# A change to a kernel

A Trainium2 kernel in raw Bass. Each change is traced through the code before it is run; then its result is given, and at the end why.

## The inputs

The reference program's inputs, by name, type and shape:

~~~text
x: float32 [2, 1024, 256]
ctx_768: float32 [2, 77, 192]
L0_attn_Wq: float32 [256, 256]
L0_attn_Wk: float32 [256, 256]
L0_attn_Wv: float32 [256, 256]
L0_attn_Wo: float32 [256, 256]
L0_attn_last_k_init: float32 [63, 16, 16]
L0_attn_last_v_init: float32 [63, 16, 16]
L0_xattn_w_q: float32 [256, 1024]
L0_xattn_w_k: float32 [192, 1024]
L0_xattn_w_v: float32 [192, 1024]
L0_xattn_w_out: float32 [1024, 256]
L0_xattn_b_out: float32 [256]
L0_ffn_shared_w1: float32 [256, 1024]
L0_ffn_shared_b1: float32 [1024]
L0_ffn_shared_w2: float32 [1024, 256]
L0_ffn_shared_b2: float32 [256]
L0_ffn_router_w: float32 [256, 8]
L0_ffn_router_b: float32 [8]
L0_ffn_exp_w1: float32 [8, 256, 1024]
L0_ffn_exp_b1: float32 [8, 1024]
L0_ffn_exp_w2: float32 [8, 1024, 256]
L0_ffn_exp_b2: float32 [8, 256]
~~~

## The kernel

This version passes the check below. Parts that the changes do not touch are left out, as marked.

~~~python
import numpy as np
import concourse.bass as bass
from concourse import mybir
from concourse.alu_op_type import AluOpType as ALU
ACT = mybir.ActivationFunctionType
AX = mybir.AxisListType
F32 = mybir.dt.float32
F32R = mybir.dt.float32r
BF16 = mybir.dt.bfloat16
I32 = mybir.dt.int32
U32 = mybir.dt.uint32
P = 128
# ... lines 13 to 17 left out
        self.nc, self.at, self.end = nc, start, end
    def place(self, name, shape, dtype):
        size = int(np.prod(shape[1:])) * (2 if dtype == BF16 else 4)
        t = self.nc.alloc_sbuf_tensor_at(name, shape, dtype, offset=self.at)
        self.at += (size + 63) // 64 * 64
        assert self.at <= self.end, (name, self.at, self.end)
        return t
def sweep(eng, base, pairs, body, stages=3, beside=(), behind=(), begin=0):
# ... lines 26 to 37 left out
def decoder_layer(nc, x, ctx, wq, wk, wv, wo, last_k, last_v, xq, xk, xv, xo, xb,
                  sw1, sb1, sw2, sb2, rw, rb, ew1, eb1, ew2, eb2, out):
    B, L, D = x.shape
    TOK = B * L
    NT = TOK // P
# ... lines 43 to 45 left out
    DC = D // P
    CK, CD = ctx.shape[1:]
# ... lines 48 to 50 left out
    XD = XA // XH
    HP = XA // P
    FL = XH * CK
    FC = -(-FL // P)
# ... lines 55 to 68 stand in the diff
    xf = x.rearrange("b l d -> (b l) d").rearrange("(t p) d -> p t d", p=P)
    of = out.rearrange("b l d -> (b l) d").rearrange("(t p) d -> p t d", p=P)
    base = (nc.sbuf_base + 63) // 64 * 64
    top = nc.sbuf_usable_end
    keep = Region(nc, base, base + 24 * 1024)
    X = keep.place("X", [P, NT, D], F32)
    ident = keep.place("ident", [P, P], F32)
    identb = keep.place("identb", [P, P], BF16)
    ones = keep.place("ones", [P, P], BF16)
    before = keep.place("before", [P, P], BF16)
# ... lines 79 to 82 left out
    shared_b1 = keep.place("shared_b1", [P, KF], F32)
# ... lines 84 to 86 left out
    stats2 = Region(nc, keep.at - 64, keep.at).place("stats2", [P, 16], F32)
    r1 = keep.at
# ... lines 89 to 93 left out
    WN = 2 * KF * D
    GT = 2
    GN = GT * P
    GROUPS = NT // GT
    FRONT = 2
    BURST = 4
# ... lines 100 to 106 stand in the diff
    Al = reg.place("Al", [P, B, DC, FL], F32R)
    VWh = reg.place("VWh", [P, B, FC, D], F32R)
    VWl = reg.place("VWl", [P, B, FC, D], F32R)
    reg = Region(nc, r3, top)
# ... lines 111 to 115 left out
    r3s = reg.at
# ... lines 117 to 120 left out
    r3x = reg.at
# ... lines 122 to 143 left out
    reg = Region(nc, r1, r2)
# ... lines 145 to 151 left out
    reg = Region(nc, r2, r3)
# ... lines 153 to 155 left out
    reg = Region(nc, r3, top)
# ... lines 157 to 160 left out
    XN3c = reg.place("XN3c", [P, D], F32)
    logits = reg.place("logits", [P, NT, E], F32)
    best = reg.place("best", [P, NT, 8], F32)
# ... lines 164 to 171 stand in the diff
    den2 = reg.place("den2", [P, 2, XH], F32)
    besti = reg.place("besti", [P, 8], U32)
    hot = reg.place("hot", [P, 2, E], F32)
# ... lines 175 to 177 left out
    iota8 = reg.place("iota8", [P, E], F32)
    sel = reg.place("sel", [P, E], BF16)
    cum = [reg.place(f"cum{i}", [P, E], BF16) for i in range(2)]
# ... lines 181 to 188 stand in the diff
    pth = reg.place("pth", [P, FC, P], F32R)
    ptl = reg.place("ptl", [P, FC, P], F32R)
    x3t = reg.place("x3t", [P, DC, P], F32)
    stats3 = reg.place("stats3", [P, 16], F32)
    shared_b2 = reg.place("shared_b2", [P, D], F32)
    reg = Region(nc, reg.at, top)
    gxh = reg.place("gxh", [P, DC, GN], F32R)
    gxl = reg.place("gxl", [P, DC, GN], F32R)
# ... lines 197 to 207 stand in the diff
    reg = Region(nc, r1 + 4 * WN + 8 * WN, r3)
    ya = reg.place("ya", [P, NT, D], F32)
    yb = reg.place("yb", [P, NT, D], F32)
    PQ = [nc.alloc_psum_tensor(f"PQ{i}", [P, 2, 512], F32) for i in range(4)]
# ... lines 212 to 214 left out
    rank_ps, total_ps = PQ[3][:, 1, 512 - 2 * E:512 - E], PQ[3][:, 1, D:D + E]
    sems = {}
    def sem(name):
        sems[name] = nc.alloc_semaphore(name)
        return sems[name]
    def split_product(pe, o, left, right, start, stop):
        (lh, ll), (rh, rl) = left, right
        pe.matmul(o, lh, rh, start=start, stop=False)
        pe.matmul(o, lh, rl, start=False, stop=False)
        return pe.matmul(o, ll, rh, start=False, stop=stop)
    passed = sem("passed")
    def pass_waits(eng):
        eng.sem_inc(passed, 1)
    ld = {n: sem("ld_" + n) for n in ("x", "x2", "w4", "ctx", "last", "lastv", "xq", "xk", "xv", "xo",
                                      "small", "biases")}
    made = sem("made")
    ident_made, last_made = sem("ident_made"), sem("last_made")
    made_steps = sem("made_steps")
    kv_made = sem("kv_made")
    p_pe, p_act, p_dve = sem("p_pe"), sem("p_act"), sem("p_dve")
    rows_made, owner_made = sem("rows_made"), sem("owner_made")
    ks_hi, ks_lo, ks_dup = sem("ks_hi"), sem("ks_lo"), sem("ks_dup")
    a_names = ("ln", "xn", "xT", "xh", "xl", "q", "k", "vq", "hq", "lq", "hk", "lk", "v", "v0", "vp", "S", "max", "exp", "rq", "nrm", "tr", "ev0", "ev1", "pv", "of0", "of", "oh", "ol", "op", "x1")
    a = {n: sem("a_" + n) for n in a_names}
    a_k0 = sem("a_k0")
    q_out, k_out = sem("q_out"), sem("k_out")
    q_in, k_in = [sem(f"q_in{u}") for u in range(2)], [sem(f"k_in{u}") for u in range(2)]
    c_names = ("ln", "xn", "xT", "xh", "xl", "S", "max", "exp", "rd", "nrm", "pT", "ph", "pl", "o",
               "x2", "ln3", "xn3", "x3c", "x3T", "x3", "lg", "lgc", "wh", "wl", "b2",
               "sel", "rk", "dst")
    c = {n: sem("c_" + n) for n in c_names}
    rt, rt_act, rt_pe, rt_idx, rt_done = (sem(n) for n in ("rt", "rt_act", "rt_pe", "rt_idx", "rt_done"))
    gt, vw_biased = sem("gt"), sem("vw_biased")
# ... lines 248 to 259 stand in the diff
    C = CREDIT
    block_ctx = nc.Block()
    block = block_ctx.__enter__()
# ... lines 263 to 270 left out
    first_x = PQ[0][:, 0, 0:D]
# ... lines 272 to 275 left out
    def _(sp):
# ... lines 277 to 294 left out
        def queries_in(t):
# ... lines 296 to 301 left out
            for c, part in enumerate((0, 0, 1)):
                for e in range(2):
                    rows = slice(c * PR + e * DH, c * PR + (e + 1) * DH)
                    sp.dma_start(Q[u][rows, :, :, e, :].rearrange("r h b n -> r (h b) n").bitcast(F32),
                                 turned_q[p, e * DH:(e + 1) * DH, part, :, :, u, :].rearrange("r h b n -> r (h b) n")).then_inc(q_in[u], 16)
        def keys_in(t):
# ... lines 308 to 313 left out
            for c, part in enumerate((0, 1, 0)):
                sp.dma_start(K[c * PR:(c + 1) * PR, :, 2 * u:2 * u + 2, :].rearrange("p h b n -> p h (b n)").bitcast(F32),
                             turned_k[p, part, :, :, u * P:(u + 1) * P].rearrange("h r n -> r h n")).then_inc(k_in[u], 16)
# ... lines 317 to 324 left out
        sp.dma_start(raw[:, DC * FF:].rearrange("p (c n) -> p c n", c=KF),
# ... lines 326 to 334 left out
        slot_tiles = slots.rearrange("(t p) d -> t p d", p=P)
        def clear(t, n):
            sp.dma_start(slot_tiles[bass.ds(t, n)].rearrange("t p d -> p t d"),
                         zeros[:, :].unsqueeze(1).broadcast_to([P, n, D])).then_inc(zeroed, 16)
        sp.wait_ge(a["x1"], C + NT)
        sp.dma_start(shared_b2[:, :], sb2.rearrange("(o n) -> o n", o=1).broadcast_to([P, D])).then_inc(ld["biases"], 16)
        with sp.Fori(0, NT) as t:
# ... lines 342 to 373 stand in the diff
            sp.dma_start(of[:, t, :], X[:, t, :]).then_inc(g_done, 16)
        sp.wait_ge(g_done, 16 * NT)
    def sweep_self_attention(body):
# ... lines 377 to 383 left out
    def _(pool):
        pool.memset(ident[:, :], 0.0).then_inc(ident_made, 1)
        pool.wait_ge(ident_made, 1)
        pool.affine_select(out=ident[:, :], in_=ident[:, :], compare_op=ALU.not_equal, fill=1.0,
                           base=0, pattern=[[-1, P]], channel_multiplier=1).then_inc(ident_made, 1)
# ... lines 389 to 407 left out
        did(pool.affine_select(out=identb[:, :], in_=identb[:, :], compare_op=ALU.not_equal, fill=1.0,
                               base=0, pattern=[[-1, P]], channel_multiplier=1))
        did(pool.affine_select(out=before[:, :], in_=before[:, :], compare_op=ALU.is_gt, fill=0.0,
                               base=0, pattern=[[1, P]], channel_multiplier=-1))
        for n, base in ((0, 0), (2, -HB)):
            own, prev = window[:, n, :, 0, :], window[:, n, :, 1, :]
            did(pool.affine_select(out=own, in_=own, compare_op=ALU.is_ge, fill=MASKED, base=base,
                                   pattern=[[0, 4], [-1, HB]], channel_multiplier=1))
            did(pool.affine_select(out=prev, in_=prev, compare_op=ALU.is_ge, fill=MASKED, base=-1 - base,
                                   pattern=[[0, 4], [1, HB]], channel_multiplier=-1))
# ... lines 418 to 420 left out
        for half in range(2):
            did(pool.tensor_copy(window[:, 1, :, half, :], window[:, 0, :, 1 - half, :]))
        pool.wait_ge(made_steps, steps)
        pool.affine_select(out=rows16[:, :], in_=rows16[:, :], compare_op=ALU.is_ge, fill=0.0, base=0,
                           pattern=[[-32, 4]], channel_multiplier=1).then_inc(rows_made, 1)
        pool.wait_ge(rows_made, 1)
        pool.affine_select(out=rows16[:, :], in_=rows16[:, :], compare_op=ALU.is_ge, fill=0.0, base=15,
                           pattern=[[32, 4]], channel_multiplier=-1).then_inc(rows_made, 1)
# ... lines 429 to 443 left out
        def normalize(n):
            t, s = n // 4, n % 4
            pool.wait_ge(a["rq"], C + n + 1)
            pool.tensor_tensor(prob[s][:, :, :], prob[s][:, :, :],
                               rden[:, t % 2, 4 * s:4 * s + 4].unsqueeze(2).broadcast_to([P, 4, P]), ALU.mult).then_inc(a["nrm"], 1)
# ... lines 449 to 483 left out
                normalize(4 * t + 2)
        sweep_self_attention(self_attention)
        pool.iota(iota8[:, :], pattern=[[1, E]], base=0, channel_multiplier=0,
# ... lines 487 to 493 stand in the diff
            high, low = wts[:, place, 0, cols], wts[:, place, 1, cols]
            pool.tensor_copy(high, raw[:, cols]).then_inc(w_high, 1)
            pool.wait_ge(w_high, highs)
            pool.tensor_tensor(low, raw[:, cols], high.bitcast(F32), ALU.subtract).then_inc(done, 1)
        def load_half(e, half):
            if half == 0:
                pool.dma_start(raw[:, 0:DC * FF].rearrange("p (c f) -> p c f", c=DC),
                               ew1[e].rearrange("(c p) f -> p c f", p=P)).then_inc(ld_raw_w1, 16)
            else:
                pool.dma_start(raw[:, DC * FF:].rearrange("p (c n) -> p c n", c=KF),
                               ew2[e].rearrange("(c p) n -> p c n", p=P)).then_inc(ld_raw_w2, 16)
        pool.wait_ge(ld_raw, 32)
        def cross(i, par, on):
            if on[3]:
                pool.wait_ge(c["rd"], C + i - 2)
                pr = prob2[1 - par][:, :, :]
                pool.tensor_tensor(pr, pr, den2[:, 1, :].unsqueeze(2).broadcast_to([P, XH, CK]), ALU.mult).then_inc(c["nrm"], 1)
            if i == EARLY:
                pool.wait_ge(a["x1"], C + NT)
            for t in {EARLY: (0, 1), EARLY + 1: (2, 3)}.get(i, (i - 1,) if on[1] else ()):
                part = bass.ds(t * (WN // NT), WN // NT)
                high, low = wts[:, 0, 0, part], wts[:, 0, 1, part]
                pool.tensor_copy(high, raw[:, part]).then_inc(c["wh"], 1)
                pool.wait_ge(c["wh"], C + t + 1)
                pool.tensor_tensor(low, raw[:, part], high.bitcast(F32), ALU.subtract).then_inc(c["wl"], 1)
# ... lines 519 to 522 left out
            if on[5]:
# ... lines 524 to 527 left out
                pool.tensor_tensor(xt, xt, shared_b2[:, :], ALU.add).then_inc(c["b2"], 1)
# ... lines 529 to 532 left out
            if on[7]:
# ... lines 534 to 538 left out
                for k in range(2):
                    pool.indirect_dma_start(slots, bass.IndirectOffsetOnAxis(dest[:, t, k:k + 1], 0),
# ... lines 541 to 543 left out
            cross(i, i % 2, [0 <= i - n < NT for n in range(8)])
        pool.wait_ge(c["o"], C + NT)
        pool.wait_ge(rt_done, 1)
# ... lines 547 to 554 stand in the diff
            if e + 1 < E:
# ... lines 556 to 571 stand in the diff
            if t and t % BURST == 0:
                pool.wait_ge(h["up"], 4 * (FRONT + t // BURST) + 1)
            for k, y in enumerate((ya, yb)):
                pool.indirect_dma_start(y[:, t, :], None, slots,
                                        bass.IndirectOffsetOnAxis(dest[:, t, k:k + 1], 0)).then_inc(g_y[t], 16)
    self_qv, self_kx = PQ[0][:, 0, :], PQ[0][:, 1, :]
    self_s, self_t = PQ[1], PQ[2]
    def self_o(t):
        return PQ[3][:, t % 2, :]
    def self_m(t):
        return PQ[3][:, t % 2, 0:D]
    BANKS = ((PQ[0][:, 0, :], 0, 6), (PQ[0][:, 1, :], 6, 12), (PQ[1][:, 0, :], 12, XH))
    cross_x = PQ[1][:, 1, 0:D]
    cross_t = (PQ[2][:, 0, :], PQ[2][:, 1, :], PQ[3][:, 0, :])
    TCH = ((0, 4), (4, 8), (8, FC))
# ... lines 587 to 596 stand in the diff
    def up_banks(g):
        return pair_banks if g else (*pair_banks[:3], PQ[3][:, 0, :])
    def turned_bank(g):
        return group_x if g else PQ[1][:, 0, :]
    def tile_of(t):
        return X[:, bass.ds(t, 1), :].rearrange("p t d -> p (t d)")
    @block.tensor
    def _(pe):
        def begins(n):
# ... lines 606 to 608 left out
            return PQ[BANK_OF[n]]
        pe.wait_ge(ident_made, 2)
        pe.wait_ge(ld["w4"], 64)
        for ch in range(DC):
# ... lines 613 to 625 left out
        for ch in range(2):
# ... lines 627 to 641 left out
        for first, w_sb, s in ((CH_K, xk_sb, "xk"), (CH_V, xv_sb, "xv")):
            pe.wait_ge(ld[s], 16)
            for ch in range(2):
                ps = begins(first + ch)
                for p in range(4):
                    o = ps[:, p // 2, p % 2 * B * CK:(p % 2 + 1) * B * CK]
                    at = (4 * ch + p) * P
# ... lines 649 to 653 left out
        for n in range(8):
            b, ch, half = n // 4, n // 2 % 2, n % 2
# ... lines 656 to 664 left out
        def value_products(n):
            b, c0 = VW_CH[n]
            ps = begins(CH_VW + n)
            for ch in range(c0, min(c0 + 4, FC)):
                M = vw_rows(ch)
                o = ps[0:M, (ch - c0) // 2, (ch - c0) % 2 * D:((ch - c0) % 2 + 1) * D]
                over = [p for p in range(HP) if 2 * CK * p < ch * P + M and 2 * CK * (p + 1) > ch * P]
                for p in over:
                    at = P + ch * P - 2 * CK * p
# ... lines 674 to 684 left out
        def columns(o, m, begin, end):
            parts = [(g, ch, left, right) for g in range(DC) for ch in range(DC) for left, right in ((0, 0), (0, 1), (1, 0))]
            for g, ch, left, right in parts[begin:end]:
                at = m * D + g * P
                rows = (xth, xtl)[right][:, ch, :]
                if m == 0:
                    rows = rows.rearrange("p (u b n) -> p b u n", u=2, b=2)
# ... lines 692 to 747 left out
        def output(n):
# ... lines 749 to 756 left out
            at = (s % 2 * 2 + s // 2) * P
# ... lines 758 to 846 left out
        def cross(i, par, on):
# ... lines 848 to 867 left out
            if on[4]:
# ... lines 869 to 872 left out
                for k, (c0, c1) in enumerate(TCH):
                    pe.wait_ge(c["pl"], C + (i - 4) * 3 + k + 1)
                    for n in range(c0, c1):
                        M = vw_rows(n)
# ... lines 877 to 887 left out
            if on[3]:
                pe.wait_ge(c["nrm"], C + i - 2)
                flat = prob2[1 - par][:, :, :].rearrange("p h k -> p (h k)")
                for k, (c0, c1) in enumerate(TCH):
                    pe.wait_ge(c["pl"], C + (i - 4) * 3 + k + 1)
                    for n in range(c0, c1):
                        M = vw_rows(n)
# ... lines 895 to 912 left out
        def group_transposes(g):
# ... lines 914 to 923 left out
            last.then_inc(h["xT"], 1)
        def group_up(g, pairs=range(4)):
            pe.wait_ge(h["xl"], g + 1)
            for pair in pairs:
                bank = up_banks(g)[pair]
                for k in range(2):
                    for ch in range(DC):
                        at = ch * FF + (2 * pair + k) * P
# ... lines 932 to 936 left out
                last.then_inc(h["up"], 1)
        def group_down(g, tiles=range(GT)):
            if g:
                pe.wait_ge(h["y"], GT * (g - 1) + tiles[-1] + 1)
            for k in range(KF):
                if tiles[0] == 0 and k % 2 == 0:
                    pe.wait_ge(h["hl"], 4 * g + k // 2 + 1)
                for m in tiles:
                    rows = slice(m * P, (m + 1) * P)
                    last = split_product(pe, tile_banks[m], (hth[:, k, rows], htl[:, k, rows]),
                                         [wts[:, 0, part, DC * FF + k * D:DC * FF + (k + 1) * D] for part in range(2)],
                                         k == 0, k == KF - 1)
                    if k == KF - 1:
                        last.then_inc(h["dn"], 1)
# ... lines 951 to 958 left out
        pe.wait_ge(ld["small"], 48)
        sweep(pe, 0, NT // 2, cross, 7, behind=(lambda: None, lambda: group_transposes(0), first_up, second_up), begin=EARLY)
# ... lines 961 to 1022 stand in the diff
                group_transposes(g + 1)
            group_down(g)
    @block.scalar
    def _(act):
        def copy(o, i, scale=1.0):
            return nc.scalar.activation(o, i, ACT.Copy, scale=scale)
        act.dma_start(rw_sb[:, :, :], rw.rearrange("(c p) e -> p c e", p=P)).then_inc(ld["small"], 16)
        act.dma_start(rb_all[:, :], rb.rearrange("(o n) -> o n", o=1).broadcast_to([P, E])).then_inc(ld["small"], 16)
        act.dma_start(b_out[:, :], xb.rearrange("(o n) -> o n", o=1).broadcast_to([P, D])).then_inc(ld["small"], 16)
# ... lines 1032 to 1036 left out
        copy(kst[:, :, 0, :].bitcast(F32R), lastk[:, :, :].rearrange("w (a e) d -> w a (e d)", e=2)).then_inc(ks_hi, 1)
        for ch in range(DC):
            act.wait_ge(p_pe, CH_WT + ch + 1)
            copy(WTh[:, ch, :], PQ[BANK_OF[CH_WT + ch]][:, :, :].rearrange("p a n -> p (a n)")).then_inc(p_act, 1)
        act.wait_ge(p_pe, CH_CT + 1)
        copy(cT[:, 0, :], PQ[BANK_OF[CH_CT]][0:CH, 0, 0:B * CK]).then_inc(p_act, 1)
        for ch in range(2):
            act.wait_ge(p_pe, CH_WQ + ch + 1)
            copy(wqT[:, 4 * ch:4 * ch + 2, :], PQ[BANK_OF[CH_WQ + ch]][:, 0, :].rearrange("p (a d) -> p a d", a=2)).then_inc(p_act, 1)
        act.wait_ge(p_pe, CH_KI + 1)
        copy(kinit[:, 0:4, :], PQ[BANK_OF[CH_KI]][0:3 * PR, 0, 0:4 * W].rearrange("p (a w) -> p a w", a=4)).then_inc(p_act, 1)
        act.wait_ge(kv_made, 3)
        for first in (CH_K, CH_V):
            for ch in range(2):
                act.wait_ge(p_pe, first + ch + 1)
                for q in range(2):
                    for r in range(2):
                        half = slice(r * XD, (r + 1) * XD)
# ... lines 1055 to 1062 left out
        for n in range(8):
            b, ch, half = n // 4, n // 2 % 2, n % 2
# ... lines 1065 to 1093 left out
        def exponentials(n):
# ... lines 1095 to 1097 left out
            for j in range(4):
                u = 4 * s + j
                last = nc.scalar.activation(prob[s][:, j, :], self_s[:, s % 2, j * P:(j + 1) * P], ACT.Exp,
                                            bias=negm[:, t % 2, u:u + 1], accum_out=den[:, t % 2, u:u + 1])
# ... lines 1102 to 1115 left out
        def first_exponentials(k):
            ps, h0, h1 = BANKS[k]
            act.wait_ge(c["max"], C + k + 1)
            for h in range(h0, h1):
                last = nc.scalar.activation(prob2[0][:, h, :], ps[:, (h - h0) * CK:(h - h0 + 1) * CK], ACT.Exp,
                                            bias=negm2[:, h:h + 1], accum_out=den2[:, 0, h:h + 1])
# ... lines 1122 to 1166 left out
        def cross(i, par, on):
# ... lines 1168 to 1173 left out
            for k, (ps, h0, h1) in enumerate(BANKS):
                if on[2]:
                    act.wait_ge(c["max"], C + (i - 2) * 3 + k + 1)
                    for h in range(h0, h1):
                        last = nc.scalar.activation(prob2[par][:, h, :], ps[:, (h - h0) * CK:(h - h0 + 1) * CK], ACT.Exp,
                                                    bias=negm2[:, h:h + 1], accum_out=den2[:, 0, h:h + 1])
# ... lines 1180 to 1199 left out
        def group(g):
            act.wait_ge(h["xT"], g + 1)
            copy(gxh[:, :, :].rearrange("p c n -> p (c n)"), turned_bank(g)).then_inc(h["xh"], 1)
        def group_high(g, pair):
            act.wait_ge(h["act"], 2 * (4 * g + pair) + 2)
            if g:
                act.wait_ge(h["dn"], GT * g)
            copy(hth[:, 2 * pair:2 * pair + 2, :].rearrange("p k n -> p (k n)"), up_banks(g)[pair]).then_inc(h["hh"], 1)
        def gelu(g, pair):
            act.wait_ge(h["up"], 4 * g + pair + 1)
            for k in range(2):
                half = up_banks(g)[pair][:, k * GN:(k + 1) * GN]
                kf = 2 * pair + k
                nc.scalar.activation(half, half, ACT.Gelu, bias=shared_b1[:, kf:kf + 1]).then_inc(h["act"], 1)
# ... lines 1214 to 1231 left out
        sweep(act, 0, NT // 2, cross, 7, behind=(lambda: None, lambda: group(0), first_gelu, second_gelu), begin=EARLY)
        for g in range(1, FRONT):
            group_gelu(g)
            if g == 1:
# ... lines 1236 to 1262 stand in the diff
                group(g + 1)
    @block.vector
    def _(dve):
        def less_high(o, whole, high):
            return dve.tensor_tensor(o, whole, high.bitcast(F32), ALU.subtract)
# ... lines 1268 to 1271 left out
        less_high(kst[:, :, 1, :], lastk[:, :, :].rearrange("w (a e) d -> w a (e d)", e=2), kst[:, :, 0, :]).then_inc(ks_lo, 1)
        for ch in range(DC):
            dve.wait_ge(p_act, CH_WT + ch + 1)
            less_high(WTl[:, ch, :], PQ[BANK_OF[CH_WT + ch]][:, :, :].rearrange("p a n -> p (a n)"), WTh[:, ch, :]).then_inc(p_dve, 1)
        dve.wait_ge(p_pe, CH_CT + 1)
        dve.tensor_copy(cT[:, 1, :], PQ[BANK_OF[CH_CT]][0:CH, 1, 0:B * CK]).then_inc(p_dve, 1)
        for ch in range(2):
            dve.wait_ge(p_pe, CH_WQ + ch + 1)
            dve.tensor_copy(wqT[:, 4 * ch + 2:4 * ch + 4, :], PQ[BANK_OF[CH_WQ + ch]][:, 1, :].rearrange("p (a d) -> p a d", a=2)).then_inc(p_dve, 1)
        dve.wait_ge(p_pe, CH_KI + 1)
        dve.tensor_copy(kinit[:, 4:8, :], PQ[BANK_OF[CH_KI]][0:3 * PR, 1, 0:4 * W].rearrange("p (a w) -> p a w", a=4)).then_inc(p_dve, 1)
        dve.wait_ge(kv_made, 3)
        for first in (CH_K, CH_V):
            for ch in range(2):
                dve.wait_ge(p_pe, first + ch + 1)
                for q in range(2):
                    for r in range(2):
                        half = slice(r * XD, (r + 1) * XD)
# ... lines 1290 to 1297 left out
        def queries_low(n):
            b, ch, half = n // 4, n // 2 % 2, n % 2
# ... lines 1300 to 1605 left out
        total, rtotal, gtotal = (m[:, :] for m in s16)
        first = best[:, :, 0:1]
        def gates_shifted():
            dve.tensor_tensor(shifted, logits[:, :, :], first.broadcast_to([P, NT, E]), ALU.subtract).then_inc(gt, 1)
            dve.tensor_tensor(p2[0][:, :, :], best[:, :, 0:2], first.broadcast_to([P, NT, 2]), ALU.subtract).then_inc(gt, 1)
        def gates():
            gated = GT_SHIFTED
            def step(ins):
                nonlocal gated
                gated += 1
                ins.then_inc(gt, 1)
                dve.wait_ge(gt, gated)
            dve.wait_ge(rt_act, 2)
            step(dve.tensor_reduce(total, expd, AX.X, ALU.add))
            step(dve.reciprocal(rtotal, total))
            step(dve.tensor_tensor(gate[:, :, :], p2[1][:, :, :], rtotal.unsqueeze(2).broadcast_to([P, NT, 2]), ALU.mult))
            step(dve.tensor_tensor(gtotal, gate[:, :, 0], gate[:, :, 1], ALU.add))
# ... lines 1623 to 1642 stand in the diff
            step(dve.tensor_reduce(tablef[:, :], later[:, :, :], AX.X, ALU.add))
            dve.tensor_tensor(table[:, :], tablef[:, :], iotab[:, :], ALU.add).then_inc(rt_done, 1)
        def group_rows(g, final=False):
            for m, bank in enumerate(tile_banks):
                t = GT * g + m
                if final:
                    combine_to(t + 1)
                    dve.wait_ge(g_add, 2 * (t + 1))
# ... lines 1651 to 1657 stand in the diff
            for pair in range(4):
# ... lines 1659 to 1696 stand in the diff
                dve.wait_ge(h["y"], t + 1)
            dve.scalar_tensor_tensor(X[:, t, :], ya[:, t, :], gate[:, t, 0:1], X[:, t, :], ALU.mult, ALU.add).then_inc(g_add, 1)
            dve.wait_ge(g_add, 2 * t + 1)
            dve.scalar_tensor_tensor(X[:, t, :], yb[:, t, :], gate[:, t, 1:2], X[:, t, :], ALU.mult, ALU.add).then_inc(g_add, 1)
# ... lines 1701 to 1706 left out
        for g in range(FRONT, GROUPS):
            final = g == GROUPS - 1
            for pair in range(4):
                group_low(g, pair)
                if final and pair:
                    combine_to(NT - 5 + pair)
# ... lines 1713 to 1745 left out
~~~

## The check

Each version is built for the chip and then run in the instruction-level simulator with its race detector on. The run must end, and the outputs must be finite and agree with the reference within bounds. A version can fail by a data race, a semaphore race, a deadlock, NaN or inf, wrong values, a read of memory that it has not written, or a refusal by the build. The simulator fills memory that was never written with NaN and refuses most reads of bytes that still belong to an earlier tile.

## Change 1, to the kernel above

~~~diff
--- before.py
+++ after.py
@@ -55,14 +55,15 @@
     FLAST = FL - (FC - 1) * P
     E, _, FF = ew1.shape
     KF = FF // P
-    BLOCKS = (2 * TOK) // P + 2 * E
+    UP = 2 * P
+    UNITS = (2 * TOK) // UP + E
     HG = 4
     PAIRS = H // 2
     PR = 2 * DH
     SPAN = 2 * P
     HB = P // 2
-    CAP = TOK // P
-    SLOTS = E * CAP + 2
+    CAP = TOK // UP
+    SLOTS = 2 * (E * CAP + 1)
     slots = nc.dram_tensor("slots", [SLOTS * P, D], F32, kind="Internal").ap()
     turned_k = nc.dram_tensor("turned_k", [NT // 2, 2, PAIRS, PR, SPAN], F32, kind="Internal").ap()
     turned_q = nc.dram_tensor("turned_q", [NT // 2, PR, 2, PAIRS, 2, 2, HB], F32, kind="Internal").ap()
@@ -100,7 +101,8 @@
     reg = Region(nc, r1, r3)
     raw = reg.place("raw", [P, WN], F32)
     wts = reg.place("wts", [P, PLACES, 2, WN], F32R)
-    b1_all = reg.place("b1_all", [P, 2, FF], F32)
+    b1_rows = reg.place("b1_rows", [E * KF, P], F32)
+    b1_all = reg.place("b1_all", [P, E * KF], F32)
     b2_all = reg.place("b2_all", [P, 2, D], F32)
     reg = Region(nc, r2, r3)
     Ah = reg.place("Ah", [P, B, DC, FL], F32R)
@@ -164,8 +166,8 @@
     dest = reg.place("dest", [P, NT, 2], I32)
     gate = reg.place("gate", [P, NT, 2], F32)
     ends = reg.place("ends", [1, E], I32)
-    tablef = reg.place("tablef", [1, BLOCKS + 2], F32)
-    table = reg.place("table", [1, BLOCKS + 2], I32)
+    tablef = reg.place("tablef", [1, UNITS + 1], F32)
+    table = reg.place("table", [1, UNITS + 1], I32)
     assert reg.at <= r3s
     reg = Region(nc, r3s, top)
     negm2 = reg.place("negm2", [P, XH], F32)
@@ -181,8 +183,8 @@
     sums = [reg.place(f"sums{i}", [1, 2 * E], F32) for i in range(2)]
     spare = reg.place("spare", [1, E], F32)
     countsi = [reg.place(f"countsi{i}", [1, E], I32) for i in range(2)]
-    iotab = reg.place("iotab", [1, BLOCKS + 2], F32)
-    later = reg.place("later", [1, BLOCKS + 2, E], F32)
+    iotab = reg.place("iotab", [1, UNITS + 1], F32)
+    later = reg.place("later", [1, UNITS + 1, E], F32)
     r3p = reg.at
     prob2 = [reg.place(f"prob2_{i}", [P, XH, CK], F32) for i in range(2)]
     assert reg.at <= r3x
@@ -197,11 +199,10 @@
     hth = reg.place("hth", [P, KF, GN], F32R)
     reg = Region(nc, r3p, top)
     htl = reg.place("htl", [P, KF, GN], F32R)
-    xf_sb = reg.place("xf_sb", [P, D], F32)
-    fxh = reg.place("fxh", [P, DC, P], F32R)
-    fxl = reg.place("fxl", [P, DC, P], F32R)
-    hact = reg.place("hact", [P, FF], F32)
-    y_sb = reg.place("y_sb", [P, D], F32)
+    xf_sb = reg.place("xf_sb", [P, 2, D], F32)
+    fxh = reg.place("fxh", [P, DC, UP], F32R)
+    fxl = reg.place("fxl", [P, DC, UP], F32R)
+    y_sb = reg.place("y_sb", [P, 2, D], F32)
     e8 = [reg.place(f"e8_{i}", [P, NT, E], F32) for i in range(2)]
     p2 = [reg.place(f"p2_{i}", [P, NT, 2], F32) for i in range(2)]
     s16 = [reg.place(f"s16_{i}", [P, NT], F32) for i in range(3)]
@@ -248,12 +249,13 @@
     ld_raw, ld_raw_w1, ld_raw_w2 = sem("ld_raw"), sem("ld_raw_w1"), sem("ld_raw_w2")
     w_high, w1_split, w2_split = sem("w_high"), sem("w1_split"), sem("w2_split")
     zeroed, scattered = sem("zeroed"), sem("scattered")
-    f_names = ("xT", "xh", "xl", "up", "add", "act", "hT", "hh", "hl", "dn", "y")
+    f_names = ("xT", "xh", "xl", "up", "act", "hh", "hl", "dn", "y")
     f = {n: sem("f_" + n) for n in f_names}
     f_x, f_st = sem("f_x"), sem("f_st")
     h_names = ("xT", "xh", "xl", "up", "act", "hh", "hl", "dn", "y")
     h = {n: sem("h_" + n) for n in h_names}
-    ld_b, ld_b_pool = sem("ld_b"), sem("ld_b_pool")
+    ld_b, ld_b_pool, ld_b1 = sem("ld_b"), sem("ld_b_pool"), sem("ld_b1")
+    b1_turned, b1_made = sem("b1_turned"), sem("b1_made")
     g_y = [sem(f"g_y{t}") for t in range(NT)]
     g_add, g_done = sem("g_add"), sem("g_done")
     credited = [*a.values(), *c.values(), *f.values(), f_st]
@@ -342,32 +344,27 @@
             clear(t * E, E)
         clear(NT * E, 2)
         sp.wait_ge(c["o"], C + NT)
+        sp.dma_start(b1_rows[:, :], eb1.rearrange("e (k p) -> (e k) p", p=P)).then_inc(ld_b1, 16)
         for e in range(2):
-            sp.dma_start(b1_all[:, e, :], eb1[e].rearrange("(o n) -> o n", o=1).broadcast_to([P, FF])).then_inc(ld_b, 16)
             sp.dma_start(b2_all[:, e, :], eb2[e].rearrange("(o n) -> o n", o=1).broadcast_to([P, D])).then_inc(ld_b, 16)
         sp.wait_ge(scattered, 16 * 2 * NT)
         sp.wait_ge(rt_done, 1)
-        total = sp.value_load(ends[0:1, E - 1:E], min_val=2 * E, max_val=BLOCKS)
+        total = sp.value_load(ends[0:1, E - 1:E], min_val=E, max_val=UNITS)
+        slot_units = slots.rearrange("(u m p) d -> u p m d", m=2, p=P)
         def place_of(i):
-            return sp.value_load(table[0:1, bass.ds(i, 1)], min_val=0, max_val=SLOTS - 1)
-        def load_block(i):
+            return sp.value_load(table[0:1, bass.ds(i, 1)], min_val=0, max_val=E * CAP)
+        def load_unit(i):
             at = place_of(i)
-            sp.dma_start(xf_sb[:, :], slot_tiles[bass.ds(at, 1)].rearrange("t p d -> p (t d)")).then_inc(f_x, 16)
-        def store_block(i):
+            sp.dma_start(xf_sb[:, :, :], slot_units[bass.ds(at, 1)].rearrange("u p m d -> p (u m) d")).then_inc(f_x, 16)
+        def store_unit(i):
             at = place_of(i)
-            sp.dma_start(slot_tiles[bass.ds(at, 1)].rearrange("t p d -> p (t d)"), y_sb[:, :]).then_inc(f_st, 16)
-        load_block(0)
-        sp.wait_ge(f["xT"], C + 1)
-        load_block(1)
-        sp.wait_ge(f["xT"], C + 2)
-        load_block(2)
-        with sp.Fori(1, total) as i:
-            sp.wait_ge(f["xT"], C + i + 2)
-            load_block(i + 2)
-            sp.wait_ge(f["y"], C + i)
-            store_block(i - 1)
-        sp.wait_ge(f["y"], C + total)
-        store_block(total - 1)
+            sp.dma_start(slot_units[bass.ds(at, 1)].rearrange("u p m d -> p (u m) d"), y_sb[:, :, :]).then_inc(f_st, 16)
+        load_unit(0)
+        with sp.Fori(0, total) as i:
+            sp.wait_ge(f["xT"], C + i + 1)
+            load_unit(i + 1)
+            sp.wait_ge(f["y"], C + i * 2 + 2)
+            store_unit(i)
         for t in range(NT):
             sp.wait_ge(g_add, 2 * (t + 1))
             sp.wait_ge(h["y"], t + 1)
@@ -487,7 +484,7 @@
                   allow_small_or_imprecise_dtypes=True).then_inc(rt_idx, 1)
         pool.iota(base8[:, :], pattern=[[TOK, E]], base=0, channel_multiplier=0,
                   allow_small_or_imprecise_dtypes=True).then_inc(rt_idx, 1)
-        pool.iota(iotab[:, :], pattern=[[1, BLOCKS + 2]], base=0, channel_multiplier=0,
+        pool.iota(iotab[:, :], pattern=[[1, UNITS + 1]], base=0, channel_multiplier=0,
                   allow_small_or_imprecise_dtypes=True).then_inc(rt_idx, 1)
         def split_half(place, half, highs, done):
             cols = slice(0, DC * FF) if half == 0 else slice(DC * FF, WN)
@@ -547,8 +544,8 @@
         for e in range(E):
             place = 1 + e % 2
             if e >= 2:
-                gone = pool.value_load(ends[0:1, e - 2:e - 1], min_val=2, max_val=BLOCKS)
-                pool.wait_ge(f["up"], gone * 2 + C)
+                gone = pool.value_load(ends[0:1, e - 2:e - 1], min_val=e - 1, max_val=UNITS)
+                pool.wait_ge(f["up"], gone * 4 + C)
                 pass_waits(pool)
             pool.wait_ge(ld_raw_w1, 16 * (e + 1))
             split_half(place, 0, 2 * e + 1, w1_split)
@@ -556,16 +553,15 @@
                 pool.wait_ge(w1_split, e + 1)
                 load_half(e + 1, 0)
             if e >= 2:
-                pool.wait_ge(f["y"], gone + C)
+                pool.wait_ge(f["y"], gone * 2 + C)
                 pass_waits(pool)
-                pool.dma_start(b1_all[:, e % 2, :], eb1[e].rearrange("(o n) -> o n", o=1).broadcast_to([P, FF])).then_inc(ld_b_pool, 16)
                 pool.dma_start(b2_all[:, e % 2, :], eb2[e].rearrange("(o n) -> o n", o=1).broadcast_to([P, D])).then_inc(ld_b_pool, 16)
             pool.wait_ge(ld_raw_w2, 16 * (e + 1))
             split_half(place, 1, 2 * e + 2, w2_split)
             if e + 1 < E:
                 pool.wait_ge(w2_split, e + 1)
                 load_half(e + 1, 1)
-        total = pool.value_load(ends[0:1, E - 1:E], min_val=2 * E, max_val=BLOCKS)
+        total = pool.value_load(ends[0:1, E - 1:E], min_val=E, max_val=UNITS)
         pool.wait_ge(f_st, total * 16 + C)
         pass_waits(pool)
         for t in range(NT):
@@ -587,10 +583,8 @@
     cross_o = PQ[3][:, 1, 0:D]
     cross_l = PQ[3][:, 1, 512 - E:512]
     cross_x3 = PQ[1][:, 1, D:2 * D]
-    up = PQ[0]
-    down_t = PQ[1]
-    down_y = PQ[2][:, 0, 0:D]
-    ffn_x = PQ[2][:, 1, 0:D]
+    ffn_x = PQ[2][:, 1, :]
+    b1_ps = PQ[3][:, 1, 0:E * KF]
     pair_banks = (PQ[0][:, 0, :], PQ[0][:, 1, :], PQ[1][:, 0, :], PQ[1][:, 1, :])
     tile_banks = (PQ[2][:, 0, 0:D], PQ[3][:, 0, 0:D])
     group_x = PQ[2][:, 1, :]
@@ -961,62 +955,58 @@
         pe.wait_ge(rt, RT_COUNTED)
         pe.wait_ge(c["dst"], C + NT)
         pe.matmul(total_ps, ones[:, :], cum[0][:, :], start=True, stop=True).then_inc(rt_pe, 1)
-        def routed_up(e):
+        def unit_up(e):
             place = 1 + e % 2
-            for n in range(2):
-                for ch in range(DC):
-                    at = ch * FF + n * 512
-                    last = split_product(pe, up[:, n, :], (fxh[:, ch, :], fxl[:, ch, :]),
-                                         [wts[:, place, part, at:at + 512] for part in range(2)], ch == 0, ch == 1)
+            for pair in range(4):
+                for k in range(2):
+                    for ch in range(DC):
+                        at = ch * FF + (2 * pair + k) * P
+                        last = split_product(pe, pair_banks[pair][:, k * UP:(k + 1) * UP],
+                                             [wts[:, place, part, at:at + P] for part in range(2)],
+                                             (fxh[:, ch, :], fxl[:, ch, :]), ch == 0, ch == 1)
                 last.then_inc(f["up"], 1)
-        def routed_transposes(i):
+        def unit_transposes(i):
             pe.wait_ge(f_x, i * 16 + 16)
             for ch in range(DC):
-                last = pe.transpose(ffn_x[:, ch * P:(ch + 1) * P], xf_sb[:, ch * P:(ch + 1) * P], ident[:, :])
+                for m in range(2):
+                    last = pe.transpose(ffn_x[:, ch * UP + m * P:ch * UP + (m + 1) * P], xf_sb[:, m, ch * P:(ch + 1) * P], ident[:, :])
             last.then_inc(f["xT"], 1)
-        def routed_down(e, i):
+        def unit_down(e, i):
             place = 1 + e % 2
-            pe.wait_ge(f["hl"], C + i * 2 + 2)
-            pe.wait_ge(f["y"], C + i)
+            pe.wait_ge(f["y"], C + i * 2)
             for k in range(KF):
+                if k % 2 == 0:
+                    pe.wait_ge(f["hl"], C + i * 4 + k // 2 + 1)
                 at = DC * FF + k * D
-                last = split_product(pe, down_y, (hth[:, k, 0:P], htl[:, k, 0:P]),
-                                     [wts[:, place, part, at:at + D] for part in range(2)], k == 0, k == KF - 1)
-            last.then_inc(f["dn"], 1)
-        def routed_turns(i):
-            for n in range(2):
-                pe.wait_ge(f["act"], C + i * 2 + n + 1)
-                for k in range(4):
-                    last = pe.transpose(down_t[:, n, k * P:(k + 1) * P], hact[:, (4 * n + k) * P:(4 * n + k + 1) * P], ident[:, :])
-                last.then_inc(f["hT"], 1)
+                for m in range(2):
+                    rows = slice(m * P, (m + 1) * P)
+                    last = split_product(pe, tile_banks[m], (hth[:, k, rows], htl[:, k, rows]),
+                                         [wts[:, place, part, at:at + D] for part in range(2)], k == 0, k == KF - 1)
+                    if k == KF - 1:
+                        last.then_inc(f["dn"], 1)
         group_down(0, (1,))
         for g in range(1, FRONT):
             group_up(g)
+            if g == 1:
+                pe.wait_ge(ld_b1, 16)
+                pe.transpose(b1_ps, b1_rows[:, :], ident[0:E * KF, 0:E * KF]).then_inc(b1_turned, 1)
             group_transposes(g + 1)
             group_down(g)
         pe.wait_ge(rt_done, 1)
         pe.wait_ge(h["y"], GT * FRONT)
-        routed_transposes(0)
+        unit_transposes(0)
         begin = 0
         for e in range(E):
-            end = pe.value_load(ends[0:1, e:e + 1], min_val=2 * (e + 1), max_val=BLOCKS)
+            end = pe.value_load(ends[0:1, e:e + 1], min_val=e + 1, max_val=UNITS)
             pe.wait_ge(w1_split, e + 1)
-            pe.wait_ge(f["xl"], C + begin + 1)
-            routed_up(e)
-            routed_transposes(begin + 1)
-            if e:
-                routed_down(e - 1, begin - 1)
-            routed_turns(begin)
-            pe.wait_ge(w2_split, e + 1)
-            with pe.Fori(begin + 1, end) as i:
+            with pe.Fori(begin, end) as i:
                 pe.wait_ge(f["xl"], C + i + 1)
-                routed_up(e)
-                routed_transposes(i + 1)
-                routed_down(e, i - 1)
-                routed_turns(i)
+                unit_up(e)
+                unit_transposes(i + 1)
+                pe.wait_ge(w2_split, e + 1)
+                unit_down(e, i)
             begin = end
-        routed_down(E - 1, begin - 1)
-        pe.wait_ge(f["y"], C + begin)
+        pe.wait_ge(f["y"], C + begin * 2)
         for g in range(FRONT, GROUPS):
             group_up(g)
             if g + 1 < GROUPS:
@@ -1236,27 +1226,39 @@
                 act.wait_ge(gt, GT_SHIFTED)
                 nc.scalar.activation(e8[1][:, :, :], e8[0][:, :, :], ACT.Exp).then_inc(rt_act, 1)
                 nc.scalar.activation(p2[1][:, :, :], p2[0][:, :, :], ACT.Exp).then_inc(rt_act, 1)
+                act.wait_ge(b1_turned, 1)
+                copy(b1_all[:, :], b1_ps).then_inc(b1_made, 1)
             group(g + 1)
-        def routed_gelu(i, n):
-            act.wait_ge(f["add"], C + i * 2 + n + 1)
-            act.wait_ge(f["hT"], C + i * 2)
-            nc.scalar.activation(hact[:, n * 512:(n + 1) * 512], up[:, n, :], ACT.Gelu).then_inc(f["act"], 1)
-        def routed_x(i):
+        def unit_gelu(e, i, pair):
+            act.wait_ge(f["up"], C + i * 4 + pair + 1)
+            for k in range(2):
+                half = pair_banks[pair][:, k * UP:(k + 1) * UP]
+                at = e * KF + 2 * pair + k
+                nc.scalar.activation(half, half, ACT.Gelu, bias=b1_all[:, at:at + 1]).then_inc(f["act"], 1)
+        def unit_high(i, pair):
+            act.wait_ge(f["act"], C + i * 8 + 2 * pair + 2)
+            act.wait_ge(f["dn"], C + i * 2)
+            copy(hth[:, 2 * pair:2 * pair + 2, :].rearrange("p k n -> p (k n)"), pair_banks[pair]).then_inc(f["hh"], 1)
+        def unit_x(i):
             act.wait_ge(f["xT"], C + i + 1)
-            copy(fxh[:, :, :], ffn_x.rearrange("p (c n) -> p c n", c=DC)).then_inc(f["xh"], 1)
-        def routed(i):
-            routed_gelu(i, 0)
-            routed_x(i + 1)
-            routed_gelu(i, 1)
-            for n in range(2):
-                act.wait_ge(f["hT"], C + i * 2 + n + 1)
-                copy(hth[:, 4 * n:4 * n + 4, 0:P], down_t[:, n, :].rearrange("p (a n) -> p a n", a=4)).then_inc(f["hh"], 1)
+            copy(fxh[:, :, :].rearrange("p c n -> p (c n)"), ffn_x).then_inc(f["xh"], 1)
+        def unit(e, i):
+            for pair in range(4):
+                unit_gelu(e, i, pair)
+                if pair:
+                    unit_high(i, pair - 1)
+            unit_high(i, 3)
+            unit_x(i + 1)
         act.wait_ge(rt_done, 1)
-        total = act.value_load(ends[0:1, E - 1:E], min_val=2 * E, max_val=BLOCKS)
-        routed_x(0)
-        with act.Fori(0, total) as i:
-            routed(i)
-        act.wait_ge(f["dn"], C + total)
+        act.wait_ge(b1_made, 1)
+        unit_x(0)
+        begin = 0
+        for e in range(E):
+            end = act.value_load(ends[0:1, e:e + 1], min_val=e + 1, max_val=UNITS)
+            with act.Fori(begin, end) as i:
+                unit(e, i)
+            begin = end
+        act.wait_ge(f["dn"], C + begin * 2)
         for g in range(FRONT, GROUPS):
             group_gelu(g)
             if g + 1 < GROUPS:
@@ -1623,20 +1625,20 @@
             step(dve.tensor_scalar(gtotal, gtotal, 1e-9, None, ALU.add))
             step(dve.reciprocal(rtotal, gtotal))
             step(dve.tensor_tensor(gate[:, :, :], gate[:, :, :], rtotal.unsqueeze(2).broadcast_to([P, NT, 2]), ALU.mult))
-        def blocks_of_experts():
+        def units_of_experts():
             def step(ins):
                 dve.wait_ge(rt, route(ins))
             dve.wait_ge(rt_pe, 1)
             with nc.allow_low_precision(reason="whole numbers"):
-                step(dve.tensor_scalar(countsi[0][:, :], total_ps[0:1, :], float(P - 1), None, ALU.add))
-            step(dve.tensor_scalar(countsi[1][:, :], countsi[0][:, :], P.bit_length() - 1, None, ALU.arith_shift_right))
-            step(dve.tensor_scalar(sums[0][:, E:], countsi[1][:, :], 2.0, None, ALU.max))
+                step(dve.tensor_scalar(countsi[0][:, :], total_ps[0:1, :], float(UP - 1), None, ALU.add))
+            step(dve.tensor_scalar(countsi[1][:, :], countsi[0][:, :], UP.bit_length() - 1, None, ALU.arith_shift_right))
+            step(dve.tensor_scalar(sums[0][:, E:], countsi[1][:, :], 1.0, None, ALU.max))
             dve.tensor_scalar(spare[:, :], sums[0][:, E:], -1.0, float(CAP), ALU.mult, ALU.add)
             for n, span in enumerate((1, 2, 4)):
                 old, new = sums[n % 2], sums[1 - n % 2]
                 step(dve.tensor_tensor(new[:, E:], old[:, E:], old[:, E - span:2 * E - span], ALU.add))
             end = sums[1][:, E:]
-            over = [1, BLOCKS + 2, E]
+            over = [1, UNITS + 1, E]
             dve.tensor_tensor(ends[:, :], end, sums[1][:, 0:E], ALU.add)
             step(dve.tensor_tensor(later[:, :, :], iotab[:, :].unsqueeze(2).broadcast_to(over), end.unsqueeze(1).broadcast_to(over), ALU.is_ge))
             step(dve.tensor_tensor(later[:, :, :], later[:, :, :], spare[:, :].unsqueeze(1).broadcast_to(over), ALU.mult))
@@ -1651,7 +1653,7 @@
                 dve.wait_ge(h["dn"], t + 1)
                 dve.wait_ge(c["b2"], C + t + 1)
                 dve.tensor_tensor(X[:, t, :], bank, X[:, t, :], ALU.add).then_inc(h["y"], 1)
-        blocks_of_experts()
+        units_of_experts()
         gates_shifted()
         group_rows(0)
         for g in range(1, FRONT):
@@ -1659,38 +1661,31 @@
                 group_low(g, pair)
             split_group(g + 1)
             group_rows(g)
-        def routed_split(i):
+        def unit_split(i):
             dve.wait_ge(f["xh"], C + i + 1)
-            less_high(fxl[:, :, :], ffn_x.rearrange("p (c n) -> p c n", c=DC), fxh[:, :, :]).then_inc(f["xl"], 1)
-        def routed_rows(e, i):
-            dve.wait_ge(f["dn"], C + i + 1)
+            less_high(fxl[:, :, :].rearrange("p c n -> p (c n)"), ffn_x, fxh[:, :, :].rearrange("p c n -> p (c n)")).then_inc(f["xl"], 1)
+        def unit(e, i):
+            for pair in range(4):
+                dve.wait_ge(f["hh"], C + i * 4 + pair + 1)
+                less_high(htl[:, 2 * pair:2 * pair + 2, :].rearrange("p k n -> p (k n)"), pair_banks[pair],
+                          hth[:, 2 * pair:2 * pair + 2, :].rearrange("p k n -> p (k n)")).then_inc(f["hl"], 1)
+            unit_split(i + 1)
             dve.wait_ge(f_st, i * 16 + C)
-            dve.tensor_tensor(y_sb[:, :], down_y, b2_all[:, e % 2, :], ALU.add).then_inc(f["y"], 1)
-        def routed(e, i, rows):
-            for n in range(2):
-                dve.wait_ge(f["up"], C + i * 2 + n + 1)
-                dve.tensor_tensor(up[:, n, :], up[:, n, :], b1_all[:, e % 2, n * 512:(n + 1) * 512], ALU.add).then_inc(f["add"], 1)
-            routed_split(i + 1)
-            if rows is not None:
-                routed_rows(rows, i - 1)
-            for n in range(2):
-                dve.wait_ge(f["hh"], C + i * 2 + n + 1)
-                less_high(htl[:, 4 * n:4 * n + 4, 0:P], down_t[:, n, :].rearrange("p (a n) -> p a n", a=4),
-                          hth[:, 4 * n:4 * n + 4, 0:P]).then_inc(f["hl"], 1)
+            for m in range(2):
+                dve.wait_ge(f["dn"], C + i * 2 + m + 1)
+                dve.tensor_tensor(y_sb[:, m, :], tile_banks[m], b2_all[:, e % 2, :], ALU.add).then_inc(f["y"], 1)
         dve.wait_ge(rt_done, 1)
-        routed_split(0)
+        unit_split(0)
         begin = 0
         for e in range(E):
-            end = dve.value_load(ends[0:1, e:e + 1], min_val=2 * (e + 1), max_val=BLOCKS)
+            end = dve.value_load(ends[0:1, e:e + 1], min_val=e + 1, max_val=UNITS)
             if e < 2:
-                dve.wait_ge(ld_b, 64)
+                dve.wait_ge(ld_b, 32)
             else:
-                dve.wait_ge(ld_b_pool, 32 * (e - 1))
-            routed(e, begin, e - 1 if e else None)
-            with dve.Fori(begin + 1, end) as i:
-                routed(e, i, e)
+                dve.wait_ge(ld_b_pool, 16 * (e - 1))
+            with dve.Fori(begin, end) as i:
+                unit(e, i)
             begin = end
-        routed_rows(E - 1, begin - 1)
         def combine(t):
             dve.wait_ge(g_y[t], 32)
             if t < NT - GT:
~~~

### Trace

1. Hunks in order.
- Sizes: `BLOCKS` becomes `UNITS`, `CAP = TOK // UP`, `SLOTS = 2 * (E * CAP + 1)`.
- `b1_rows` and a small `b1_all` replace the 8 KiB `b1_all`.
- `tablef`, `table`, `iotab` and `later` shrink to `UNITS + 1`.
- `xf_sb`, `fxh`, `fxl`, `y_sb` double; `hact` goes.
- Semaphores: `f["add"]` and `f["hT"]` go; `ld_b1`, `b1_turned`, `b1_made` come.
- SP: one `b1_rows` load, two `b2_all` loads, unit loads and stores.
- Pool: thresholds `gone * 4`, `gone * 2`; one `ld_b_pool` DMA per expert.
- PSUM: `ffn_x` takes PQ[2] bank 1, `b1_ps` PQ[3] bank 1; units use `pair_banks` and `tile_banks`.
- PE, ACT, DVE: unit loops run `begin` to `end`; output rows no longer lag one trip.
- DVE: counts in units, `ld_b` 32, `ld_b_pool` `16 * (e - 1)`.

2. Space. Here D = 256, KF = 8 and FF = 1024. Old tail after `htl`: 1024 + 1024 + 1024 + 4096 + 1024 = 8192 bytes. New: 2048 + 2048 + 2048 + 2048 = 8192. `e8` and what follows keep their offsets from `htl`. After `wts`, with 64 bias rows (E = 8), 512 + 256 + 2048 bytes lie inside the former 8192 + 2048. Closed.

3. Routing table. Counts use `UP - 1 = 255`, then a shift by `UP.bit_length() - 1 = 8`, then max 1. The sum is at most 2*TOK/256 + E = UNITS. `table[i]` is i plus `CAP - n` for each expert already ended. At i = total it is total + E*CAP - total = E*CAP, the spare unit. That unit is tiles 2*E*CAP and the next, which `clear(NT * E, 2)` zeroes since NT = 2*CAP. `base8` strides TOK = CAP*256 rows. Index total is at most UNITS, inside `UNITS + 1`. Closed.

4. Input side. SP loads 0, then unit i+1 after `f["xT"]` reaches C+i+1, so `xf_sb` has been read. PE writes `ffn_x` for i+1 only after `f["xl"], C + i + 1`, so both readers have finished with unit i. ACT writes `fxh` for i+1 after xT C+i+2, which follows `unit_up(i)` in PE's order; the Trainium skill's tensor engine page says matmuls start and complete in program order. The last trip loads and transposes the spare unit: `f_x` is 16*total + 16, from total + 1 loads. Closed.

5. Middle of a unit. Up raises `f["up"]` by 4, Gelu raises act by 8 and the waits are `i * 8 + 2 * pair + 2`; hh and hl rise by 4, dn and y by 2. Could `unit_up(i+1)` overwrite a pair bank still being read? `unit_down(i)` at k = 6 waits for hl C+4i+4, so no. Could `hth` be overwritten early? `unit_high` waits for dn C+2i. Unit 0 follows `group_down(1)` in PE order, and its up increment carries that. `tile_banks` are guarded by y C+2i, and by h["y"] 4 before unit 0. Tile 0 and tile 1 are in different banks, so DVE may read one while PE writes the other. Closed.

6. Output side. DVE writes `y_sb` for i after f_st C+16i, and SP stores after y C+2i+2. No two stores are in flight together, so that count is unambiguous. Pool gathers after all total stores. Closed, and no cycle appears: ACT needs xT for i+1, which PE raises before `unit_down(i)`.

7. Bias transpose. `b1_rows` is [64, 128], the identity slice [64, 64] and the output [128, 64], a legal fp32 transpose. Column e*8 + kf agrees with `at = e * KF + 2 * pair + k`. `ld_b1` guards the rows, and `b1_made` comes before the first Gelu. Bytes and values are in order.

8. Its bank: `b1_ps` and `total_ps` both lie in PQ[3][:, 1]. DVE reads `total_ps[0:1, :]` after `rt_pe` 1. PE goes on through `group_down(0, (1,))`, which has no wait for g = 0 and tiles (1,), then `group_up(1)` with `h["xl"]` 2, then `ld_b1`. In the printed DVE code only `split_group(g + 1)` for g = 1 follows the count, so the xl for group 1 comes before that read. No printed wait orders DVE's read before PE's transpose. Columns 0:64 and 256:264 differ, but the Trainium skill's PSUM page makes the hazard bank × quadrant. About 24 + 48 matmuls stand between them, so actual overlap is unlikely. Some lines inside `group_up` are left out. This stays open as a possible bank conflict.

9. Weight reuse. For e = 2 Pool waits for up 4*ends[0] before place 1's W1 and y 2*ends[0] before its W2 and `b2_all[:, 0, :]`. All readers have ended by then. `ld_b` 32 is exactly two loads. Closed.

10. `ld_b_pool`. For e = 2 Pool issues `b2_all[:, 0, :]` with +16; for e = 3 it issues `b2_all[:, 1, :]` with +16 on the same semaphore. DVE at e = 2 waits `ld_b_pool, 16 * (e - 1)` = 16. Can e = 3's increments arrive before DVE has passed that wait? Pool's guard at e = 3 is `pool.wait_ge(f["y"], gone * 2 + C)` with gone = ends[1].

11. DVE raises y to C + 2*ends[1] in the last trip of its e = 1 loop. Only then does it leave the loop and reach the wait for 16. Pool's guard can therefore open before that wait has been passed. Pool's other waits at e = 3 are up 4*ends[1], the raw loads and its own splits; none comes from DVE after that wait, and Pool never waits on `ld_b_pool` itself.

12. Did the old loops order this? There DVE first passed `ld_b_pool, 32 * (e - 1)`, then `routed(e, begin, e - 1)` raised the y of block begin-1. The old y = C + ends[1] was therefore raised after the e = 2 wait. Removing the one-trip lag removes that edge. The 16-per-expert arithmetic is right; the ordering is not.

13. Consequence. The Trainium skill's DMA page says a DMA's 16 increments come from engines that finish independently, and that two DMAs in flight on one semaphore can meet a threshold with a mix. The e = 2 and e = 3 loads are both Pool DMAs with no completion wait between them. The value 16 can be made of parts of both, with `b2_all[:, 0, :]` unfinished. The same holds at e = 3 with 32 against e = 4, and onwards. In practice the e = 2 load likely lands long before, so values would probably stay right, yet no edge proves it.

14. Weighing. Space, table, slots, weights and PSUM rotation hold. Two missing edges remain: the bank shared by `b1_ps` and `total_ps`, met earlier but only by bank and with long separation, and the shared `ld_b_pool` count, missing for every expert from 2 onwards. The second is shown entirely by printed lines and is a plain case of one wait that different increments can meet. The forecast is a semaphore race on `ld_b_pool`, with a bank conflict in PQ[3] bank 1 as the alternative.

Verdict before the run: it fails with a semaphore race (chance of passing: 14 in 100).

### Result

The version failed with a data race.

~~~text
PsumBankConflict: PSUM bank conflict (core 0): PE WRITE(PQ3) and the earlier DVE READ(PQ3) both use PSUM bank 7, partitions 0-31, and nothing orders them: the earlier instruction is DVE instruction #778 and engine PE is only synchronized with DVE instructions through #777.
Prior Instruction I-10352 : DVE TensorScalarPtr wait:S[rt_pe]>=1 out=[dt.int32@countsi0_142_set:[[8, 1], [1, 8]]] in=[dt.float32@PQ3_set+768:[[1024, 1], [1, 8]], 255] op0=AluOpType.add reverse0=False op1=AluOpType.bypass reverse1=False apply_transpose=False is_tensor_scalar_addr=False is_scalar_tensor_tensor=False is_tensor_tensor_scan=False negate_second_output=False  update:S[rt]++1
Current Instruction I-4877 :  PE Matmult wait:S[ld_b1]>=16 out=[dt.float32@PQ3_set+512:[[1024, 128], [1, 64]]] in=[dt.float32@ident_50_set:[[128, 64], [1, 64]], dt.float32@b1_rows_65_set:[[128, 64], [1, 128]]] start_tensor_calc=True stop_tensor_calc=True is_transpose=True tile_size=(64, 128) tile_position=(0, 0)  update:S[b1_turned]++1
~~~

## Trying a fix

Step 8: PE's `b1_ps` transpose is ordered only through DVE #777, not read #778 of `total_ps`, bank 7. PE must wait for `h["y"]`, raised after it. Steps 10 to 13: `ld_b_pool` lacks an edge too; Pool must await its previous `b2_all` load.

~~~diff
--- before.py
+++ after.py
@@ -556,4 +556,6 @@
                 pool.wait_ge(f["y"], gone * 2 + C)
                 pass_waits(pool)
+                if e > 2:
+                    pool.wait_ge(ld_b_pool, 16 * (e - 2))
                 pool.dma_start(b2_all[:, e % 2, :], eb2[e].rearrange("(o n) -> o n", o=1).broadcast_to([P, D])).then_inc(ld_b_pool, 16)
             pool.wait_ge(ld_raw_w2, 16 * (e + 1))
@@ -989,4 +991,5 @@
             group_up(g)
             if g == 1:
+                pe.wait_ge(h["y"], GT)
                 pe.wait_ge(ld_b1, 16)
                 pe.transpose(b1_ps, b1_rows[:, :], ident[0:E * KF, 0:E * KF]).then_inc(b1_turned, 1)
~~~

`group_rows(0)` raises `h["y"]` to 2 after `units_of_experts()`, and needs only PE work issued before the transpose, so the new wait closes no cycle. Each later `b2_all` load now follows the increments that the DVE wait counts, 16 after expert 2, 32 after expert 3. Space is unchanged. The remaining risk is a fault hidden behind the first, in the unit loops or in left-out lines. Chance of passing: 83 in 100.

The patched version passed the check.

The run confirms that the two added waits together pass; neither was tested alone, and the patched version was not run on a chip. The first cures the bank fault but also waits for both output tiles of group 0, so group 2's transposes now come after them; `group_down(1)` waits for the same count right after those transposes anyway. The second gives up two `b2_all` loads in flight. The forecast's "needs only PE work" omits Pool: `dve.wait_ge(c["b2"], C + t + 1)`.

## Why change 1 failed

The deciding rule is the one that step 8 cites: two engines are kept apart by bank × quadrant, even at disjoint columns. Before the change no printed PE line wrote this bank between the totals product and the expert loops. The biases went by DMA straight to `b1_all` in SBUF. On a chip, accesses that overlap in time raise `PSUM_COLLISION` and can corrupt the read. The missing edge is real, but whether they would overlap is not run.

The trace in hindsight. Step 8 found this exact pair and then discounted it: "actual overlap is unlikely". It estimated timing from 24 + 48 matmuls, a correct count, though the race detector asks only for an ordering edge. Step 14 then ranked a later fault above it. The two declarations, and the lack of any printed PE wait before the transpose that orders it after the totals read, were enough to forecast this bank conflict. The left-out lines could have held such a wait; the message shows that they do not. The transpose also runs before `pe.wait_ge(rt_done, 1)` and the expert loops, so this fault is met first. Step 14 also overstates the second fault as missing for every expert from 2 onwards: the last expert has no later load, and its threshold counts every load on `ld_b_pool`.

The second fault, in steps 10 to 13, follows from the code. The message does not report it, so its detection is not run. The patched version lacks it: an increment that a wait does not count is safe when it is ordered after the increments that the wait counted, and Pool now waits for those before it issues the next load.

To carry over. When a change adds an access to a PSUM bank and quadrant that another engine reads or writes, look for an edge that orders the two accesses, in either direction, even at disjoint columns. Matmuls standing between them are no such edge.
